# A change to a kernel

A Trainium2 kernel in raw Bass. Each change is traced through the code before it is run; then its result is given, and at the end why.

## The inputs

The reference program's inputs, by name, type and shape:

~~~text
x: float32 [4, 512, 512]
ctx_2048: float32 [4, 64, 512]
mask_BxSxS2_ff0: float32 [4, 512, 64]
g_xattn: float32 [2]
g_ffn: float32 [2]
L0_xattn_wq: float32 [512, 2048]
L0_xattn_wk: float32 [512, 512]
L0_xattn_wv: float32 [512, 512]
L0_xattn_wo: float32 [2048, 512]
L0_xattn_wk_ctx: float32 [512, 512]
L0_xattn_wv_ctx: float32 [512, 512]
L0_xattn_q_norm_w: float32 [128]
L0_xattn_k_norm_w: float32 [128]
L0_ffn_gate_w: float32 [16, 512]
L0_ffn_w_gate: float32 [16, 512, 352]
L0_ffn_w_up: float32 [16, 512, 352]
L0_ffn_w_down: float32 [16, 352, 512]
L0_ffn_sw_gate: float32 [512, 704]
L0_ffn_sw_up: float32 [512, 704]
L0_ffn_sw_down: float32 [704, 512]
L1_xattn_wq: float32 [512, 512]
L1_xattn_bq: float32 [512]
L1_xattn_wk: float32 [512, 512]
L1_xattn_bk: float32 [512]
L1_xattn_wv: float32 [512, 512]
L1_xattn_bv: float32 [512]
L1_xattn_wo: float32 [512, 512]
L1_xattn_bo: float32 [512]
L1_ffn_w1: float32 [2048, 512]
L1_ffn_g1: float32 [512]
L1_ffn_w2: float32 [2048, 512]
L1_ffn_g2: float32 [512]
L1_ffn_w3: float32 [512, 2048]
L1_ffn_g3: float32 [2048]
~~~

## The kernel

This version passes the check below. Parts that the changes do not touch are left out, as marked.

~~~python
from contextlib import ExitStack
import numpy as np
import concourse.bass as bass
from concourse import mybir
F32 = mybir.dt.float32
F32R = mybir.dt.float32r
BF16 = mybir.dt.bfloat16
F16 = mybir.dt.float16
I32 = mybir.dt.int32
ALU = mybir.AluOpType
ACT = mybir.ActivationFunctionType
AX = mybir.AxisListType
P = 128
B = 4
L = 512
D = 512
KD = D // P
NT = B * L // P
BT = L // P
T = 64
HD = 128
KVH = 4
GH = 4
KEYS = T + L
E = 16
TOPK = 4
I = 352
IS = 704
# ... lines 29 to 40 left out
class Chain:
    def __init__(self, eng, sem):
        self.eng, self.sem, self.before, self.count = eng, sem, 0, 0
    def base(self, before):
        self.before, self.count = before, 0
# ... lines 46 to 48 left out
    def order(self):
        self.eng.wait_ge(self.sem, self.before + self.count)
class Scope:
# ... lines 52 to 57 left out
    def sb(self, name, shape, dt=F32):
        return self.ctx.enter_context(self.nc.sbuf_tensor(f"{self.stage}_{name}", shape, dt))
    def ps(self, name, shape, dt=F32):
        return self.ctx.enter_context(self.nc.psum_tensor(f"{self.stage}_{name}", shape, dt))
    def sem(self, name):
        self.sems.append(self.nc.alloc_semaphore(f"{self.stage}_{name}"))
        return self.sems[-1]
def hold(eng):
    eng.nop(nofuse=True)
def mm3(pe, out, lhs_hi, lhs_lo, rhs_hi, rhs_lo, first, last):
    pe.matmul(out, lhs_hi, rhs_lo, start=first, stop=False)
    pe.matmul(out, lhs_lo, rhs_hi, start=False, stop=False)
    return pe.matmul(out, lhs_hi, rhs_hi, start=False, stop=last)
def attention0_stage(nc, x, ident, tri, gates, xT, xh, xl, next_weights, next_loaded, xn_dram, x_in, ctx_in, wq_in, wk_in, wv_in, wo_in, wkc_in, wvc_in, qw_in, kw_in, g_xattn, g_ffn,
                     consts, kctx_dram, vctx_dram, ffn_in, tern_dram, total_dram, mean):
    PE_ORDER = {"last": "W0 W1 W2 W3 R0 P0 P1 V0 R1 P2 V1 P3 V2 R2 P4 V3 R3 V4", -3: "Z0 Z1 R0 R1 R2 R3 C0 C1",
                -2: "k0 k1 q0 q1 H0 q2 q3 H1",
                -1: "k0 k1 G0 K T R q0 q1 q2 q3",
                "first": "S0 S1 k0 k1 G1 S2 R q0 S3 q1 K T q2 q3",
                0: "S0 W0 W1 S1 W2 W3 P0 k0 k1 S2 R P1 V0 q0 P2 V1 S3 P3 K V2 q1 T P4 V3 q2 V4 q3",
                1: "S0 W0 W1 S1 W2 W3 P0 k0 k1 S2 R P1 V0 S3 K q0 T V1 q1 q2 q3",
                2: "S0 W0 W1 S1 W2 W3 P0 k0 k1 S2 R P1 V0 q0 S3 P2 V1 K q1 T V2 q2 q3",
                3: "S0 W0 W1 S1 W2 W3 P0 k0 k1 S2 R P1 V0 q0 P2 V1 S3 P3 K V2 q1 T V3 q2 q3"}
# ... lines 81 to 94 stand in the diff
    BEGIN, END = -3, SLOTS + 2
# ... lines 96 to 101 stand in the diff
    AHEAD = {"S": 0, "W": -2, "k": 2, "P": -1, "V": -1, "K": 1, "T": 1, "q": 2, "R": 5}
    def steps(order, s):
        kind = s if s < 0 else "first" if s == 0 else "last" if s == SLOTS else s % BT
# ... lines 105 to 113 left out
    def bank_order(firsts):
        taken = []
        for s in range(BEGIN, END):
            for name, i in steps(PE_ORDER, s):
# ... lines 118 to 124 left out
                elif live(s, AHEAD[name]):
                    taken.append((name, s + AHEAD[name], i))
        return {use: (n % 2, taken[n - 2] if n > 1 else None) for n, use in enumerate(taken)}
    A_USE = bank_order("WkVqCG")
    TR_USE = bank_order("PKTZRH")
# ... lines 130 to 146 left out
    def tile(t):
        return t + 1
    def opened(t):
        return t + 2
    def batch(t):
        return t // BT + 1
    def head(h):
        return lambda t: GH * t + h + 1
    def turn(kt):
        return lambda t: 14 * (t // BT) + (0, 2, 5, 9)[t % BT] + kt + 1
# ... lines 157 to 160 left out
    def until(eng, sem, count, t, m):
        if m is not None:
            assert count(t) > 0
            eng.wait_ge(sem, count(t) + (count(t + PERIOD) - count(t)) * m)
        elif count(t) > 0:
            eng.wait_ge(sem, count(t))
    def keys(t):
        return T + P * (t % BT + 1)
    def par(t):
        return t // BT % 2
    with ExitStack() as ctx:
        s_ = Scope(nc, ctx, "a0")
# ... lines 173 to 175 left out
        wkvh = s_.sb("wkvh", [P, KD, 2 * HD], F32R)
        wkvl = s_.sb("wkvl", [P, KD, 2 * HD], F32R)
        cw = {n: s_.sb(f"cos_{n}", [P, BT, HD]) for n in "qk"}
        sw = {n: s_.sb(f"sin_{n}", [P, BT, 2, HD // 2]) for n in "qk"}
        kw = s_.sb("kw", [P, HD])
        causal = s_.sb("causal", [P, P], BF16)
# ... lines 182 to 199 stand in the diff
        ssc, msc, src = (s_.sb(n, [P, 2, KVH]) for n in ("ssc", "msc", "src"))
        nmax, rs, rec = (s_.sb(n, [P, 2, GH]) for n in ("nmax", "rs", "rec"))
        pw = s_.sb("pw", [P, 2, 512])
# ... lines 203 to 207 left out
        wrow = sq[:].rearrange("p h d -> p (h d)")[:, 0:2 * HD].rearrange("p (j d) -> p j d", j=2)
        ctx_raw = qa[:].rearrange("p u h d -> p (u h d)")[:, 0:2 * D].rearrange("p (t d) -> p t d", t=2)
        wkv = pw[:].rearrange("p u n -> p (u n)").rearrange("p (k a n) -> p k a n", k=KD, a=2)
        even, odd = (pr[u][:].rearrange("p h n -> p (h n)") for u in range(2))
# ... lines 212 to 224 stand in the diff
        TR = s_.ps("TR", [P, 2, 512])
        A = s_.ps("A", [P, 2, 512])
        ctx_loaded, tab_loaded, raw_loaded = s_.sem("ctx_loaded"), s_.sem("tab_loaded"), s_.sem("raw_loaded")
# ... lines 228 to 231 left out
        late_ready = s_.sem("late_ready")
        ident_loaded, causal_loaded, gates_loaded, tri_loaded = (s_.sem(n) for n in ("ident_loaded", "causal_loaded", "gates_loaded", "tri_loaded"))
        x_loaded = [s_.sem(f"x_loaded{b}") for b in range(B)]
        x_stats, x_var, x_rstd, xn_ready, xn_turned, xT_ready, gates_ready = (s_.sem(n) for n in (
            "x_stats", "x_var", "x_rstd", "xn_ready", "xn_turned", "xT_ready", "gates_ready"))
        whi_ready, wlo_ready, xhi_ready, xlo_ready = (s_.sem(n) for n in ("whi_ready", "wlo_ready", "xhi_ready", "xlo_ready"))
        s_full, o_full, wo_full, q_full, kv_full, ck_full, cv_full = (s_.sem(n) for n in (
            "s_full", "o_full", "wo_full", "q_full", "kv_full", "ck_full", "cv_full"))
# ... lines 240 to 245 stand in the diff
        ck_sq, ck_sum, ck_done, ck_ms, ck_rs, ck_ready, ck_copied, cv_copied = (s_.sem(n) for n in (
            "ck_sq", "ck_sum", "ck_done", "ck_ms", "ck_rs", "ck_ready", "ck_copied", "cv_copied"))
        ck_stored, cv_stored, ck_loaded, cv_loaded = (s_.sem(n) for n in ("ck_stored", "cv_stored", "ck_loaded", "cv_loaded"))
# ... lines 249 to 256 left out
        SPLIT = KEYS // 2
# ... lines 258 to 261 left out
            return slice(t % PERIOD * P, (t % PERIOD + 1) * P)
        def key_cols(t):
# ... lines 264 to 269 stand in the diff
                def load_pair(g, dst, first_in, second_in, sem):
                    for a, src in enumerate((first_in, second_in)):
                        sp.dma_start(dst[:, :, a], src[:, bass.ds(g * HD, HD)].rearrange("(k p) n -> p k n", p=P)).then_inc(sem, 16)
                def load_q(g):
                    sp.dma_start(raw[:], wq_in[:, bass.ds(g * GH * HD, GH * HD)].rearrange("(k p) n -> p k n", p=P)).then_inc(raw_loaded, 16)
                def load_o(g):
                    sp.dma_start(raw[:], wo_in[bass.ds(g * GH * HD, GH * HD), :].rearrange("(k p) n -> p k n", p=P)).then_inc(raw_loaded, 16)
# ... lines 277 to 283 left out
                    sp.dma_start(tern_piece(n // FFN_PIECES, n % FFN_PIECES), tern[:, n % 2]).then_inc(tern_stored[n % 2], 16)
                def load_x(b):
# ... lines 286 to 295 stand in the diff
                def store_values(c):
                    sp.wait_ge(cv_copied, c + 1)
                    sp.dma_start(vctx_dram[c * P:(c + 1) * P], vc[:, c]).then_inc(cv_stored, 16)
# ... lines 299 to 308 left out
                sp.dma_start(causal_in, consts["causal"]).then_inc(causal_loaded, 16)
                for k in range(KD):
                    sp.dma_start(wvc[k], wvc_in[k * P:(k + 1) * P]).then_inc(wvc_loaded, 16)
                sp.dma_start(graw[:, :, 0], g_xattn.partition_broadcast(P), allow_slow_non_contiguous=True).then_inc(gates_loaded, 16)
                sp.dma_start(graw[:, :, 1], g_ffn.partition_broadcast(P), allow_slow_non_contiguous=True).then_inc(gates_loaded, 16)
                for b in range(1, B):
# ... lines 315 to 322 left out
                load_piece(0)
                load_piece(1)
# ... lines 325 to 330 stand in the diff
                sp.wait_ge(cv_stored, 32)
                for s in range(SLOTS):
# ... lines 333 to 340 stand in the diff
                        if s % PERIOD == 3:
                            sp.wait_ge(wlo_ready, 8 * g)
# ... lines 343 to 363 left out
                    if s == NEXT_WEIGHTS_SLOT:
                        sp.wait_ge(xlo_ready, s + 4)
                        for j, (src, pieces) in enumerate(zip(next_weights, ([(0, IS)], [(IS // P * P, IS), (0, IS // P * P)]))):
                            for k in range(KD):
                                at = L + j * IS
                                for lo, hi in pieces:
                                    sp.dma_start(xT[:, k, at:at + hi - lo], src[k * P:(k + 1) * P, lo:hi]).then_inc(next_loaded[j][k], 16)
# ... lines 371 to 388 left out
            def _(act):
                act.wait_ge(ident_loaded, 16)
                act.activation(ident_b[:], ident[:], ACT.Copy).then_inc(half_ready, 1)
                def do(name, i, s, m):
                    if name == "z":
                        act.wait_ge(ctx_turned, i + 1)
                        act.activation(ctxT[i], TR[:, TR_USE["Z", i, 0][0]].rearrange("p (k t) -> p k t", k=KD),
                                       ACT.Copy).then_inc(ctx_copied, 1)
                    if name == "r" and s < SLOTS and row(s, 5, i) is not None:
                        t = row(s, 5, i)
                        act.wait_ge(xn_turned, t + 1)
                        act.activation(xT[:, :, tok(t)], TR[:, TR_USE["R", t, 0][0]].rearrange("p (k t) -> p k t", k=KD),
                                       ACT.Copy).then_inc(xT_ready, 1)
                    if name == "u" and (s == BEGIN or s % PERIOD == PERIOD - 3):
                        t = 0 if s == BEGIN else s + 3
                        if live(t, 0):
                            act.wait_ge(wkv_loaded, 32 * (t // PERIOD + 1))
                            until(act, kv_full, tile, t - 1, m)
                            act.activation(wkvh[:], wkv.rearrange("p k a n -> p k (a n)"), ACT.Copy).then_inc(kvh_ready, 1)
                    if name == "c":
# ... lines 409 to 411 left out
                        act.activation(csq, A[:, A_USE["C", i, 0][0]].rearrange("p (h d) -> p h d", h=KVH), ACT.Square).then_inc(ck_sq, 1)
                    if name == "h":
                        act.wait_ge(ck_turned, i + 1)
                        act.activation(kcT[:, i], TR[:, TR_USE["H", i, 0][0]].rearrange("p (h n) -> p h n", h=KVH), ACT.Copy).then_inc(ck_copied, 1)
                    if name == "d":
                        act.wait_ge(cv_full, i + 1)
                        act.activation(vc[:, i], A[:, A_USE["G", i, 0][0]], ACT.Copy).then_inc(cv_copied, 1)
# ... lines 419 to 425 stand in the diff
                    if name == "L" and s == SLOTS:
                        act.wait_ge(xT_ready, PERIOD + BT)
                        for k in (0, 2):
                            act.activation(xh[:, k:k + 2], xT[:, k:k + 2, 0:L], ACT.Copy).then_inc(xh_ready, 1)
                    if name == "w" and (s == BEGIN or s % PERIOD in (1, PERIOD - 2)):
                        part = 1 if s % PERIOD == 1 else 0
                        t = 0 if s == BEGIN else s + (2, -1)[part]
                        if live(t, 0):
                            until(act, raw_loaded, loads(part), t, m)
                            until(act, (q_full, wo_full)[part], (tile, opened)[part], t - 1, m)
                            for k in range(KD):
                                act.activation(whi[:, part, k], raw[:, k], ACT.Copy).then_inc(whi_ready, 1)
# ... lines 438 to 441 left out
                    if name == "x" and live(s, 3):
# ... lines 443 to 446 left out
                        act.activation(xch[:, t % 2], xT[:, :, tok(t)], ACT.Copy).then_inc(xhi_ready, 1)
                    if name == "e" and live(s, 0):
# ... lines 449 to 454 left out
                    if name == "n" and live(s, 0):
                        h = ACT_HEAD
                        until(act, s_rec, head(h), s, m)
                        act.activation(pr[s % 2][:, h, 0:keys(s)], pr[s % 2][:, h, 0:keys(s)], ACT.Copy,
                                       scale=rec[:, s % 2, h:h + 1]).then_inc(p_act, 1)
                    if name == "g" and live(s, -1):
                        t = s - 1
# ... lines 462 to 471 stand in the diff
                        act.activation(oth[:], A[:, A_USE["V", t, 0][0]], ACT.Copy).then_inc(o_hi, 1)
                    if name == "k" and live(s, 1):
                        t = s + 1
                        until(act, k_turned, tile, t, m)
                        act.activation(kT_hi[:, par(t), key_cols(t)], TR[:, TR_USE["K", t, 0][0], 0:P], ACT.Copy).then_inc(kT_ready, 1)
                    if name == "t" and live(s, 1):
                        t = s + 1
                        until(act, q_turned, tile, t, m)
                        act.activation(qT_hi, TR[:, TR_USE["T", t, 0][0]], ACT.Copy).then_inc(qT_ready, 1)
                    if name == "v" and live(s, 2):
                        t = s + 2
                        bank = A[:, A_USE["k", t, 0][0]]
# ... lines 484 to 491 stand in the diff
                        if t == 0:
                            act.wait_ge(tab_ready, TABLES)
                        act.activation(sq[:, 0:GH], A[:, A_USE["q", t, 0][0]].rearrange("p (h d) -> p h d", h=GH),
                                       ACT.Square).then_inc(q_sq, 1)
                walk(act, ACT_ORDER, do)
            @block.vector
# ... lines 498 to 509 stand in the diff
                        if t >= PERIOD:
                            ve.wait_ge(wo_done, SLOTS - PERIOD + t - PERIOD + 1)
# ... lines 512 to 518 left out
                    if name == "X" and row(s, 5, i) is not None:
# ... lines 520 to 526 left out
                        ve.tensor_scalar(xn[:, u], x[:, t % PERIOD], mv[:, u, 0:1], rstd[:, u:u + 1], ALU.subtract, ALU.mult).then_inc(xn_ready, 1)
                    if name == "r":
# ... lines 529 to 531 left out
                        ve.tensor_copy(xT[:, :, tok(t)], S[:, i].rearrange("p (k t) -> p k t", k=KD)).then_inc(xT_ready, 1)
                    if name == "L" and s == SLOTS + 1:
                        for n, k in enumerate((0, 2)):
                            ve.wait_ge(xh_ready, n + 1)
                            ve.tensor_tensor(xl[:, k:k + 2], xT[:, k:k + 2, 0:L], xh[:, k:k + 2].bitcast(F32), ALU.subtract).then_inc(xl_ready, 1)
                    if name == "b":
                        ve.wait_ge(kw_loaded, 16)
                        ve.tensor_scalar(kw[:], wrow[:, 1], float(np.sqrt(np.float32(HD))), None, ALU.mult).then_inc(tab_ready, 1)
                        ve.wait_ge(tab_ready, 3)
                    if name == "u":
                        ve.wait_ge(kvh_ready, 1)
                        ve.tensor_tensor(wkvl[:], wkv.rearrange("p k a n -> p k (a n)"), wkvh[:].bitcast(F32), ALU.subtract).then_inc(kvl_ready, 1)
                    if name == "w":
# ... lines 545 to 547 left out
                        ve.tensor_tensor(cw[q][:], cw["q"][:], wr.unsqueeze(1).broadcast_to([P, BT, HD]), ALU.mult).then_inc(tab_ready, 1)
                        swapped = wr.rearrange("p (s d) -> p s d", s=2)[:, ::-1, :].unsqueeze(1).broadcast_to([P, BT, 2, HD // 2])
                        ve.tensor_tensor(sw[q][:], sw["q"][:], swapped, ALU.mult).then_inc(tab_ready, 1)
                        if i == 1:
                            ve.wait_ge(causal_loaded, 16)
                            ve.tensor_copy(causal[:], causal_in).then_inc(tab_ready, 1)
                            ve.wait_ge(tab_ready, TABLES)
                    if name == "c":
                        ve.wait_ge(ck_sq, i + 1)
                        ve.tensor_reduce(ssc[:, i], csq, AX.X, ALU.add).then_inc(ck_sum, 1)
                        ve.tensor_tensor(kc[:, i], A[:, A_USE["C", i, 0][0]].rearrange("p (h d) -> p h d", h=KVH),
                                         kw[:].unsqueeze(1).broadcast_to([P, KVH, HD]), ALU.mult).then_inc(ck_done, 1)
                    if name == "M" and live(s, 0):
                        until(ve, s_full, head(i), s, m)
                        ve.tensor_reduce(nmax[:, s % 2, i:i + 1], pair(s, i), AX.X, ALU.max, negate=True).then_inc(s_max, 1)
                    if name == "j" and s == TOTAL_SLOT and i == 0:
                        ve.wait_ge(piece_used, PIECES)
                        ve.tensor_reduce(thr[:], sabs[:].rearrange("p (j o) -> p j o", j=3), AX.X, ALU.add).then_inc(total_ready, 1)
                    if name == "j" and s == TOTAL_SLOT + 1 and i == 0:
                        ve.wait_ge(total_loaded, 16)
                        ve.tensor_reduce(mean[:], pw[:, 0, 0:3 * P].rearrange("p (q j) -> p j q", j=3), AX.X, ALU.add).then_inc(mean_ready, 1)
# ... lines 569 to 574 left out
                    if name == "j" and (s, i) in TERNS:
# ... lines 576 to 583 left out
                        ve.scalar_tensor_tensor(tern[:, u], pw[:, u], thr[:, j:j + 1], below, ALU.is_gt, ALU.subtract).then_inc(piece_used, 1)
                    if name == "N" and live(s, 0):
# ... lines 586 to 588 left out
                            until(ve, s_rec, head(i), s, m)
                            ve.tensor_scalar(pr[s % 2][:, i, 0:keys(s)], pr[s % 2][:, i, 0:keys(s)], rec[:, s % 2, i:i + 1], None,
                                             ALU.mult).then_inc(p_dve, 1)
# ... lines 592 to 598 stand in the diff
                        until(ve, kT_ready, tile, t, m)
                        ve.tensor_tensor(kT_lo[:, par(t), key_cols(t)], TR[:, TR_USE["K", t, 0][0], 0:P], kT_hi[:, par(t), key_cols(t)].bitcast(F32),
                                         ALU.subtract).then_inc(kT_lo_ready, 1)
                    if name == "t" and live(s, 1) and i == 0:
                        t = s + 1
                        until(ve, qT_ready, tile, t, m)
                        ve.tensor_tensor(qT_lo, TR[:, TR_USE["T", t, 0][0]], qT_hi.bitcast(F32), ALU.subtract).then_inc(qT_lo_ready, 1)
                    if name == "D" and live(s, -2):
# ... lines 607 to 611 left out
                        ve.scalar_tensor_tensor(xi, A[:, A_USE["W", t, 0][0]], gates[:, 0:1], xi, ALU.mult, ALU.add).then_inc(wo_done, 1)
                    if name == "B" and live(s, -1):
                        t = s - 1
                        until(ve, o_hi, tile, t, m)
                        ve.tensor_tensor(otl[:], A[:, A_USE["V", t, 0][0]], oth[:].bitcast(F32), ALU.subtract).then_inc(o_lo, 1)
                    if name == "v" and live(s, 2):
                        t = s + 2
                        bank = A[:, A_USE["k", t, 0][0]]
                        until(ve, kv_act, tile, t, m)
                        ve.tensor_tensor(qa[:, t % 2, GH], bank[:, 0:HD], cw["k"][:, t % BT], ALU.mult)
                        until(ve, q_add, tile, t - 2, m)
                        ve.tensor_tensor(qb[:, t % 2, GH].rearrange("p (s d) -> p s d", s=2),
                                         bank[:, 0:HD].rearrange("p (s d) -> p s d", s=2)[:, ::-1, :],
                                         sw["k"][:, t % BT], ALU.mult).then_inc(kv_done, 1)
                    if name == "E" and live(s, 2):
# ... lines 627 to 629 left out
                        ve.tensor_reduce(ssq[:, t % 2], sq[:], AX.X, ALU.add).then_inc(q_sum, 1)
# ... lines 631 to 633 left out
                        ve.tensor_tensor(qb[:, t % 2, 0:GH].rearrange("p h (s d) -> p h s d", s=2),
                                         bank.rearrange("p (h s d) -> p h s d", h=GH, s=2)[:, :, ::-1, :],
                                         sw["q"][:, t % BT:t % BT + 1].broadcast_to([P, GH, 2, HD // 2]), ALU.mult).then_inc(q_rot, 1)
                walk(ve, DVE_ORDER, do)
            @block.gpsimd
            def _(pool):
                pool.wait_ge(tab_ready, 2)
                def do(name, i, s, m):
# ... lines 642 to 645 left out
                    if name == "w" and (s == BEGIN or s % PERIOD in (1, PERIOD - 2)):
                        part = 1 if s % PERIOD == 1 else 0
                        t = 0 if s == BEGIN else s + (2, -1)[part]
                        if live(t, 0):
                            for k in range(KD):
                                until(pool, whi_ready, chunk(part, k), t, m)
                                pool.tensor_tensor(wlo[:, part, k], raw[:, k], whi[:, part, k].bitcast(F32),
                                                   ALU.subtract).then_inc(wlo_ready, 1)
                    if name == "x" and live(s, 3):
                        t = s + 3
                        until(pool, xhi_ready, tile, t, m)
                        pool.tensor_tensor(xcl[:, t % 2], xT[:, :, tok(t)], xch[:, t % 2].bitcast(F32), ALU.subtract).then_inc(xlo_ready, 1)
# ... lines 658 to 674 left out
                    if name == "u" and s % PERIOD == PERIOD - 3:
                        t = s + 3
                        if live(t, 0):
                            pool.wait_ge(kvh_ready, t // PERIOD + 1)
                            pool.tensor_tensor(wkvl[:], wkv.rearrange("p k a n -> p k (a n)"), wkvh[:].bitcast(F32), ALU.subtract).then_inc(kvl_ready, 1)
                    if name == "c":
                        pool.wait_ge(ck_sum, i + 1)
                        pool.tensor_tensor(msc[:, i], ssc[:, i], heps[:, 0:KVH], ALU.add).then_inc(ck_ms, 1)
                        pool.wait_ge(ck_ms, i + 1)
                        pool.tensor_tensor(src[:, i], msc[:, i], mhalf[:, 0:KVH], ALU.pow).then_inc(ck_rs, 1)
                        pool.wait_ge(ck_done, i + 1)
                        pool.wait_ge(ck_rs, i + 1)
                        pool.tensor_tensor(kc[:, i], kc[:, i], src[:, i].unsqueeze(2).broadcast_to([P, KVH, HD]), ALU.mult).then_inc(ck_ready, 1)
                walk(pool, POOL_ORDER, do)
            @block.tensor
            def _(pe):
# ... lines 691 to 693 left out
                def bank_of_A(name, t, s, m):
                    bank, before = A_USE[name, t, 0]
                    if before is not None:
                        sem, count = {"W": (wo_done, tile), "V": (o_lo, tile), "q": (q_rot, tile), "k": (kv_done, tile),
                                      "C": (ck_done, tile), "G": (cv_copied, tile)}[before[0]]
                        until(pe, sem, count, before[1], m)
                    return A[:, bank]
# ... lines 701 to 707 stand in the diff
                def do(name, i, s, m):
                    if name == "Z":
                        pe.wait_ge(ctx_loaded, 16)
# ... lines 711 to 721 left out
                    if name == "G":
                        pe.wait_ge(wvc_loaded, 16 * KD)
                        bank = bank_of_A("G", i, s, m)
                        for k in range(KD):
                            last = pe.matmul(bank, ctxT[i][:, k], wvc[k], start=k == 0, stop=k == KD - 1)
                        last.then_inc(cv_full, 1)
                    if name == "H":
                        pe.wait_ge(ck_ready, i + 1)
                        bank = bank_of_TR("H", i, 0, s, m)
                        for h in range(KVH):
                            last = pe.transpose(bank[:, h * P:(h + 1) * P], kc[:, i, h], ident[:])
                        last.then_inc(ck_turned, 1)
                    if name == "R" and row(s, 5, i) is not None:
                        t = row(s, 5, i)
                        pe.wait_ge(xn_ready, t + 1)
                        if s == SLOTS:
                            pe.wait_ge(s_exp, GH * SLOTS)
# ... lines 739 to 772 left out
                    if name == "k":
# ... lines 774 to 779 left out
                        for k in (2 * i, 2 * i + 1):
                            last = mm3(pe, bank, xch[:, t % 2, k], xcl[:, t % 2, k], wkvh[:, k], wkvl[:, k], k == 0, k == KD - 1)
                        if i == 1:
                            last.then_inc(kv_full, 1)
                    if name == "q":
# ... lines 785 to 788 left out
                        last = mm3(pe, A[:, A_USE["q", t, 0][0]], xch[:, t % 2, i], xcl[:, t % 2, i], whi[:, 0, i], wlo[:, 0, i],
# ... lines 790 to 792 left out
                    if name == "P":
# ... lines 794 to 798 left out
                        for h in range(GH):
                            if last_block(t, i):
                                last = pe.transpose(bank[0:T, h * P:(h + 1) * P], pr[t % 2][:, h, i * P:i * P + T], ident[:])
                            else:
                                last = pe.transpose(bank[:, h * P:(h + 1) * P], pr[t % 2][:, h, i * P:(i + 1) * P], ident[:])
                        last.then_inc(p_turned, 1)
# ... lines 805 to 822 stand in the diff
                        pe.transpose(bank[:, 0:P], qa[:, t % 2, GH], ident[:]).then_inc(k_turned, 1)
                    if name == "T":
                        until(pe, q_ready, tile, t, m)
                        bank = bank_of_TR("T", t, 0, s, m)
                        for h in range(GH):
# ... lines 828 to 830 left out
def ffn0_front_stage(nc, x, ident, tri, gates, xT, xh, xl, w_loaded, gate_in, consts, sd_in, ex_raw, ex_loaded, ex_weights,
# ... lines 832 to 845 left out
    with ExitStack() as ctx:
# ... lines 847 to 886 left out
        DN = s.ps("DN", [P, 2, 512])
# ... lines 888 to 899 left out
        flat = lambda t: t[:].rearrange("p t e -> p (t e)")
        def late(t):
# ... lines 902 to 906 left out
        def weight_pieces():
            first = [(0, 0, slice(0, P))] + [(0, k, slice(0, IS)) for k in range(1, KD)] + [(0, 0, slice(P, IS))]
# ... lines 909 to 913 left out
        with nc.Block() as block:
            @block.sync
            def _(sp):
# ... lines 917 to 931 left out
                for i in range(NT):
                    if i == NT - BT:
                        sp.wait_ge(gu_full, NI * B)
# ... lines 935 to 952 left out
            def _(pe):
                def turn(i):
                    pe.wait_ge(xn_ready, i - BT + 1)
                    if i >= BT + 2:
                        pe.wait_ge(copied, i - BT - 1)
                    for k in range(KD):
                        last = pe.transpose(DN[:, i % 2, k * P:(k + 1) * P], ring[:, i % RING, k * P:(k + 1) * P], ident[:])
                    last.then_inc(turned, 1)
# ... lines 961 to 1313 left out
def experts_stage(nc, ident, xn_dram, y_dram, y_stored, wg_in, wu_in, wd_in, raw, loaded, ids, slot_weight, xg, gathered, eo, added, load_next,
# ... lines 1315 to 1322 left out
    with ExitStack() as ctx:
        s = Scope(nc, ctx, "e")
        whi, wlo, xgh, xgl, sil, midh, midl = homes["sbuf"]
        TR, GUP, MID, DN = homes["psum"]
# ... lines 1327 to 1357 left out
        with nc.Block() as block:
# ... lines 1359 to 1416 left out
            def _(pe):
                def turn(e):
                    pe.wait_ge(gathered[e % 2], 16 * NS * (e // 2 + 1))
                    if e >= 1:
                        pe.wait_ge(x_lo, e)
                    for t in range(NS):
                        for k in range(KD):
                            last = pe.transpose(TR[:, t, k * P:(k + 1) * P], xg[:, e % 2, t, k * P:(k + 1) * P], ident[:])
                    last.then_inc(x_turned, 1)
# ... lines 1426 to 1697 left out
def attention1_ffn1_homes(nc, kept, right, sb):
    def at_right(name, shape, dt=F32):
        return right.enter_context(nc.sbuf_tensor(name, shape, dt, side="right"))
# ... lines 1701 to 1731 left out
def attention1_ffn1_stage(nc, x, x_loaded, ident, gates, wT, sq, bq, gsw, gbo, mask, kbd, vbd, g12, g3, w12T, w3T, at, out, prefetch, homes):
    PE_ORDER = "S0 U0 P0 Q0 P1 V0 K0 T0 V1 Y0"
    ACT_ORDER = "q0 t0 i0 t1 c0 v0 k0 e0 O0"
    DVE_ORDER = "D0 o0 M0 b0 x0 N0 Y0 m0"
# ... lines 1736 to 1792 left out
    with ExitStack() as ctx:
        s_ = Scope(nc, ctx, "af")
        (cx, xq, xqT, qs, qT, p, pT, o, oq, oqT, y, floor, vbias, stats, mv, var, root, unroot, rec, sx, pm, inv, reco, so) = (homes[n] for n in (
            "cx xq xqT qs qT p pT o oq oqT y floor vbias stats mv var root unroot rec sx pm inv reco so").split())
# ... lines 1797 to 1810 left out
        p_turned, p_copied, o_full, o_ready, oq_ready, oq_turned, oq_copied, y_full, y_ready = (s_.sem(n) for n in (
# ... lines 1812 to 2064 left out
                        ve.tensor_scalar(f_xqT[:, u].rearrange("p k t -> p (k t)"), f_TB[later(TB_USE["T", s, 0])][:], BIG, None,
                                         ALU.subtract).then_inc(f_xq_copied, 1)
# ... lines 2067 to 2231 left out
def build(nc, a, consts, out):
    with ExitStack() as ctx:
        def sb(scope, name, shape, dt=F32):
            return scope.enter_context(nc.sbuf_tensor(name, shape, dt))
# ... lines 2236 to 2242 left out
        kctx_dram = nc.dram_tensor("ctx_keys", (KVH, HD, B * T), F32).ap()
        vctx_dram = nc.dram_tensor("ctx_values", (B * T, KVH * HD), F32).ap()
# ... lines 2245 to 2247 left out
        with nc.sbuf_tensor("expert_out", OUT, F32, side="right") as eo, nc.sbuf_tensor("expert_raw", RAW, F32, side="right") as raw:
            pass
        rows = ctx.enter_context(ExitStack())
        xT = rows.enter_context(nc.sbuf_tensor("xT", [P, KD, B * L], F32, side="right"))
        xh, xl = (rows.enter_context(nc.sbuf_tensor(q, [P, KD, L], F32R, side="right")) for q in ("xh", "xl"))
# ... lines 2253 to 2262 left out
        with ExitStack() as layer:
# ... lines 2264 to 2285 left out
            bridge.enter_context(nc.sbuf_tensor("expert_out_kept", OUT, F32, side="right"))
            bridge.enter_context(nc.sbuf_tensor("expert_raw_kept", RAW, F32, side="right"))
            with ExitStack() as experts:
# ... lines 2289 to 2293 left out
                psum = [experts.enter_context(nc.psum_tensor(f"e_{q}", shape, F32)) for q, shape in (
# ... lines 2295 to 2305 left out
        with ExitStack() as weights:
# ... lines 2307 to 2310 left out
            g3 = weights.enter_context(nc.sbuf_tensor("g3", [P, F1], F32, side="right"))
# ... lines 2312 to 2360 left out
~~~

## The check

Each version is built for the chip and then run in the instruction-level simulator with its race detector on. The run must end, and the outputs must be finite and agree with the reference within bounds. A version can fail by a data race, a semaphore race, a deadlock, NaN or inf, wrong values, a read of memory that it has not written, or a refusal by the build. The simulator fills memory that was never written with NaN and refuses most reads of bytes that still belong to an earlier tile.

## Change 1, to the kernel above

~~~diff
--- before.py
+++ after.py
@@ -81,14 +81,14 @@
     ACT_ORDER = {"last": "g0 g1 g2 g3 g4 o L", -3: "z0 z1 r0 r1 r2 r3 x u w c0",
                  -2: "c1 x v h0 f h1",
                  -1: "x v d0 k t r f l y",
-                 "first": "x e0 e1 v d1 r e2 n e3 k t f",
-                 0: "x e0 j0 e1 g0 j1 v e2 r g1 n g2 j2 e3 g3 k t g4 o f",
-                 1: "x e0 j0 e1 g0 j1 v u e2 r g1 n w j2 e3 k t o f",
-                 2: "w x e0 j0 e1 g0 j1 v e2 r g1 n j2 e3 g2 k t o f",
-                 3: "x e0 l j0 e1 g0 j1 v e2 r g1 n g2 j2 e3 g3 k t o f"}
-    DVE_SLOT = "M0 M1 N0 L D X l v M2 N1 N2 j0 j1 M3 N3 k t B E A"
-    DVE_ORDER = {"last": "A0 A1 X0 D X1 r0 A2 X2 r1 A3 X3 r2 r3 B", -3: "A0 A1 X0 A2 X1 A3 X2 X3 b u c0 w0 c1 w1", -2: "v A E", -1: "z v X k t E A l", "first": DVE_SLOT,
-                 0: DVE_SLOT, 1: DVE_SLOT, 2: "M0 M1 N0 L D X v M2 N1 N2 j0 M3 N3 k t j1 B E A", 3: DVE_SLOT}
+                 "first": "x e0 e1 V2 V1 v d1 r V e2 n e3 k t f",
+                 0: "x e0 j0 e1 g0 j1 v e2 r V g1 n g2 j2 e3 g3 k t g4 o f",
+                 1: "x e0 j0 e1 g0 j1 v u e2 r V g1 n w j2 e3 k t o f",
+                 2: "w x e0 j0 e1 g0 j1 v e2 r V g1 n j2 e3 g2 k t o f",
+                 3: "x e0 l j0 e1 g0 j1 v e2 r V g1 n g2 j2 e3 g3 k t o f"}
+    DVE_SLOT = "M0 M1 N0 L D G0 X l v M2 N1 G1 N2 V j0 G2 M3 G3 N3 k t j1 G4 B E A"
+    DVE_ORDER = {"last": "A0 A1 X0 D X1 r0 A2 X2 r1 A3 X3 r2 r3 B", -3: "A0 A1 X0 A2 X1 A3 X2 X3 b u c0 w0 c1 w1", -2: "v A E", -1: "v X k t E A l", "first": "M0 M1 N0 X V2 V1 v M2 N1 N2 V M3 N3 k t E A",
+                 0: DVE_SLOT, 1: DVE_SLOT, 2: "M0 M1 N0 L D G0 X v M2 N1 G1 N2 V j0 M3 G2 N3 k t j1 B E A", 3: DVE_SLOT}
     POOL_ORDER = {"last": "r0 r1 r2 r3", -3: "r0 r1 r2 r3 x w c0", -2: "x c1 r", -1: "q x r", "first": "x q p0 p1 r",
                   0: "x q p0 p1 r", 1: "x q p0 u p1 w r", 2: "w q x p0 p1 r", 3: "x q p0 p1 r"}
     SLOTS, PERIOD = KVH * B * BT, B * BT
@@ -96,6 +96,7 @@
     NEXT_WEIGHTS_SLOT = SLOTS - 5
     TABLES = 8
     NH = GH + 1
+    VRING, BLOCKS = 8, BT + 1
     ACT_HEAD, DVE_HEAD = 2, 3
     def live(s, ahead):
         return 0 <= s + ahead < SLOTS
@@ -182,18 +183,21 @@
         ident_b = s_.sb("ident_b", [P, P], BF16)
         xch = s_.sb("xch", [P, 2, KD, P], F32R)
         xcl = s_.sb("xcl", [P, 2, KD, P], F32R)
-        vf = s_.sb("vf", [P, 2, BT + 1, HD])
+        v_hi = s_.sb("v_hi", [P, VRING, HD], F32R)
+        v_raw = s_.sb("v_raw", [P, 3, HD])
+        kc_in = s_.sb("kc_in", [P, T])
         xn = s_.sb("xn", [P, 2, D])
         stats, mv = s_.sb("stats", [P, 2, 6]), s_.sb("mv", [P, 2, 2])
         veps, rstd = s_.sb("veps", [P, 2]), s_.sb("rstd", [P, 2])
         graw = s_.sb("graw", [P, 2, 2])
-        kT = s_.sb("kT", [P, 2, KEYS])
+        kT_hi = s_.sb("kT_hi", [P, 2, KEYS], F32R)
         qa = s_.sb("qa", [P, 2, NH, HD])
         qb = s_.sb("qb", [P, 2, NH, HD])
         sq = s_.sb("sq", [P, NH, HD])
-        qT = s_.sb("qT", [P, 2, GH * P])
+        qT_hi = s_.sb("qT_hi", [P, GH * P], F32R)[:]
+        late_hi = s_.sb("late_hi", [P, GH * T], F32R)[:]
         pr = [s_.sb("pr_even", [P, GH, KEYS - P]), s_.sb("pr_odd", [P, GH, KEYS])]
-        pT = s_.sb("pT", [P, 2, GH * P])
+        pT_hi = s_.sb("pT_hi", [P, 2, GH * P], F32R)
         oth = s_.sb("oth", [P, GH * P], F32R)
         otl = s_.sb("otl", [P, GH * P], F32R)
         ssq, msq, srq = (s_.sb(n, [P, 2, NH]) for n in ("ssq", "msq", "srq"))
@@ -212,13 +216,14 @@
         ctxT = [home.rearrange("p (k n) -> p k n", k=KD) for home in (even[:, 0:D], tern[:].rearrange("p u n -> p (u n)").bitcast(F32))]
         csq = even[:, 2 * D:3 * D].rearrange("p (h d) -> p h d", h=KVH)
         wkc = odd[:, 0:KD * D].rearrange("p (k n) -> p k n", k=KD)
-        wvc = (pT[:, 0], pT[:, 1], vf[:, 1, 0:KVH].rearrange("p j d -> p (j d)"), kT[:, 1, 0:D])
-        q_and_late = qT
-        kc = q_and_late[:].rearrange("p t (h d) -> p t h d", h=KVH)
-        pT_late = q_and_late[:, 1, 0:GH * T]
-        causal_in = kT[:, 0, KEYS - P:KEYS]
-        (kT_hi, qT_hi), (kT_lo, qT_lo) = ((flat[:, 0:2 * KEYS].rearrange("p (u n) -> p u n", u=2), flat[:, 2 * KEYS:2 * KEYS + GH * P])
-                                          for flat in (home[:].rearrange("p k n -> p (k n)") for home in (xh, xl)))
+        wvc = [xT[:, k, 3 * L:3 * L + D] for k in range(KD)]
+        kc = xT[:, 0:2, 2 * L:2 * L + D].rearrange("p t (h d) -> p t h d", h=KVH)
+        causal_in = xT[:, 2, 2 * L:2 * L + P]
+        of_xh, of_xl = (home[:].rearrange("p k n -> p (k n)") for home in (xh, xl))
+        pT_lo = of_xh[:, 0:2 * GH * P].rearrange("p (u n) -> p u n", u=2)
+        v_lo = of_xh[:, 2 * GH * P:2 * GH * P + VRING * HD].rearrange("p (j d) -> p j d", j=VRING)
+        kT_lo = of_xl[:, 0:2 * KEYS].rearrange("p (u n) -> p u n", u=2)
+        qT_lo, late_lo = of_xl[:, 2 * KEYS:2 * KEYS + GH * P], of_xl[:, 2 * KEYS + GH * P:2 * KEYS + GH * P + GH * T]
         kcT = odd[:, 0:2 * D].rearrange("p (t h n) -> p t h n", t=2, h=KVH)
         vc = odd[:, 2 * D:4 * D].rearrange("p (t n) -> p t n", t=2)
         S = s_.ps("S", [P, 4, 512])
@@ -240,6 +245,7 @@
         p_turned, q_turned, k_turned, ck_turned = (s_.sem(n) for n in ("p_turned", "q_turned", "k_turned", "ck_turned"))
         s_max, s_exp, s_rec, p_act, p_dve, p_pool = (s_.sem(n) for n in ("s_max", "s_exp", "s_rec", "p_act", "p_dve", "p_pool"))
         pT_ready, o_hi, o_lo, wo_done = (s_.sem(n) for n in ("pT_ready", "o_hi", "o_lo", "wo_done"))
+        pT_lo_ready, v_hi_ready, v_lo_ready = (s_.sem(n) for n in ("pT_lo_ready", "v_hi_ready", "v_lo_ready"))
         qT_ready, kT_ready = s_.sem("qT_ready"), s_.sem("kT_ready")
         qT_lo_ready, kT_lo_ready, ckT_ready, ckT_lo_ready = (s_.sem(n) for n in ("qT_lo_ready", "kT_lo_ready", "ckT_ready", "ckT_lo_ready"))
         kv_act, kv_done = s_.sem("kv_act"), s_.sem("kv_done")
@@ -264,6 +270,12 @@
             return slice(T + t % BT * P, T + (t % BT + 1) * P)
         def last_block(t, i):
             return i == t % BT + 1
+        def block_at(t, i):
+            return BLOCKS * (t // BT) + i
+        def upper_half(ap):
+            return ap.rearrange("p (h q) -> p h q", h=GH)[:, :, T:P]
+        def by_head(ap):
+            return ap.rearrange("p (h q) -> p h q", h=GH)
         with nc.Block() as block:
             @block.sync
             def _(sp):
@@ -286,10 +298,10 @@
                     sp.dma_start(x[:, b * BT:(b + 1) * BT], x_in[b].rearrange("(t p) d -> p t d", p=P)).then_inc(x_loaded[b], 16)
                 def load_keys(n):
                     rows_of = slice(n % B * T, (n % B + 1) * T)
-                    sp.dma_start(kT[:, n % 2, 0:T], kctx_dram[n // B, :, rows_of]).then_inc(ck_loaded, 16)
+                    sp.dma_start(kc_in[:], kctx_dram[n // B, :, rows_of]).then_inc(ck_loaded, 16)
                 def load_values(n):
                     rows_of = slice(n % B * T, (n % B + 1) * T)
-                    sp.dma_start(vf[0:T, n % 2, 0], vctx_dram[rows_of, n // B * HD:(n // B + 1) * HD]).then_inc(cv_loaded, 16)
+                    sp.dma_start(v_raw[0:T, BLOCKS * n % 3], vctx_dram[rows_of, n // B * HD:(n // B + 1) * HD]).then_inc(cv_loaded, 16)
                 def store_keys(c):
                     sp.wait_ge(ck_copied, c + 1)
                     sp.dma_start(kctx_dram.rearrange("h d n -> d h n")[:, :, c * P:(c + 1) * P], kcT[:, c]).then_inc(ck_stored, 16)
@@ -325,6 +337,7 @@
                 store_keys(1)
                 store_values(0)
                 sp.wait_ge(cv_stored, 16)
+                sp.wait_ge(late_ready, 1)
                 load_values(0)
                 store_values(1)
                 sp.wait_ge(ck_stored, 32)
@@ -333,8 +346,8 @@
                     g = s // PERIOD + 1
                     if s % BT == 1 and live(s, BT - 1):
                         t = batch_next(s)
-                        if t >= 2 * BT:
-                            sp.wait_ge(o_full, tile(t - BT - 1))
+                        sp.wait_ge(ckT_lo_ready, t // BT)
+                        sp.wait_ge(v_lo_ready, block_at(t, 0) - 2)
                         load_keys(t // BT)
                         load_values(t // BT)
                     if g < KVH:
@@ -419,7 +432,7 @@
                     if name == "l" and live(s, 1):
                         t = s + 1
                         act.wait_ge(ck_loaded, 16 * batch(t))
-                        act.activation(kT_hi[:, par(t), 0:T], kT[:, par(t), 0:T], ACT.Copy).then_inc(ckT_ready, 1)
+                        act.activation(kT_hi[:, par(t), 0:T], kc_in[:], ACT.Copy).then_inc(ckT_ready, 1)
                     if name == "y":
                         act.wait_ge(gates_loaded, 32)
                         act.activation(gates[:], graw[:].rearrange("p l s -> p (l s)"), ACT.Tanh).then_inc(gates_ready, 1)
@@ -462,10 +475,9 @@
                         until(act, p_turned, turn(i), t, m)
                         bank = TR[:, TR_USE["P", t, i][0]]
                         if last_block(t, i):
-                            act.activation(pT_late[0:T].rearrange("p (h q) -> p h q", h=GH), bank[0:T].rearrange("p (h q) -> p h q", h=GH)[:, :, T:P],
-                                           ACT.Copy).then_inc(pT_ready, 1)
+                            act.activation(by_head(late_hi[0:T]), upper_half(bank[0:T]), ACT.Copy).then_inc(pT_ready, 1)
                         else:
-                            act.activation(pT[:, i % 2], bank, ACT.Copy).then_inc(pT_ready, 1)
+                            act.activation(pT_hi[:, i % 2], bank, ACT.Copy).then_inc(pT_ready, 1)
                     if name == "o" and live(s, -1):
                         t = s - 1
                         until(act, o_full, tile, t, m)
@@ -484,8 +496,21 @@
                         until(act, kv_full, tile, t, m)
                         until(act, q_sum, tile, t - 1, m)
                         act.activation(sq[:, GH], bank[:, 0:HD], ACT.Square)
-                        act.activation(vf[T:P, par(t), t % BT], bank[0:T, HD:2 * HD], ACT.Copy)
-                        act.activation(vf[0:T, par(t), t % BT + 1], bank[T:P, HD:2 * HD], ACT.Copy).then_inc(kv_act, 1)
+                        j = block_at(t, t % BT)
+                        if j > 1:
+                            act.wait_ge(v_lo_ready, j - 1)
+                        act.activation(v_raw[T:P, j % 3], bank[0:T, HD:2 * HD], ACT.Copy)
+                        act.activation(v_raw[0:T, (j + 1) % 3], bank[T:P, HD:2 * HD], ACT.Copy).then_inc(kv_act, 1)
+                    if name == "V" and live(s, 2 - i):
+                        t = s + 2 - i
+                        until(act, kv_act, tile, t, m)
+                        if t % BT == 0:
+                            act.wait_ge(cv_loaded, 16 * batch(t))
+                        for block_of in (t % BT, BT) if t % BT == BT - 1 else (t % BT,):
+                            j = block_at(t, block_of)
+                            if j >= VRING:
+                                act.wait_ge(o_full, tile(BT * ((j - VRING) // BLOCKS) + BT - 1))
+                            act.activation(v_hi[:, j % VRING], v_raw[:, j % 3], ACT.Copy).then_inc(v_hi_ready, 1)
                     if name == "f" and live(s, 2):
                         t = s + 2
                         until(act, q_full, tile, t, m)
@@ -498,12 +523,26 @@
             def _(ve):
                 ve.memset(mhalf[:], -0.5).then_inc(tab_ready, 1)
                 ve.memset(heps[:], HD * 1e-6).then_inc(tab_ready, 1)
-                for u in range(2):
-                    ve.memset(vf[T:P, u, BT], 0.0).then_inc(late_ready, 1)
+                ve.memset(v_raw[:], 0.0).then_inc(late_ready, 1)
+                for late in (late_hi, late_lo):
+                    ve.memset(late[T:P].bitcast(F32), 0.0).then_inc(late_ready, 1)
                 def do(name, i, s, m):
-                    if name == "z":
-                        ve.wait_ge(ck_turned, 2)
-                        ve.memset(pT_late, 0.0).then_inc(late_ready, 1)
+                    if name == "G" and live(s, -1) and i <= (s - 1) % BT + 1:
+                        t = s - 1
+                        until(ve, pT_ready, turn(i), t, m)
+                        bank = TR[:, TR_USE["P", t, i][0]]
+                        if last_block(t, i):
+                            ve.tensor_tensor(by_head(late_lo[0:T]), upper_half(bank[0:T]), by_head(late_hi[0:T]).bitcast(F32),
+                                             ALU.subtract).then_inc(pT_lo_ready, 1)
+                        else:
+                            ve.tensor_tensor(pT_lo[:, i % 2], bank, pT_hi[:, i % 2].bitcast(F32), ALU.subtract).then_inc(pT_lo_ready, 1)
+                    if name == "V" and live(s, 2 - i):
+                        t = s + 2 - i
+                        for block_of in (t % BT, BT) if t % BT == BT - 1 else (t % BT,):
+                            j = block_at(t, block_of)
+                            ve.wait_ge(v_hi_ready, j + 1)
+                            ve.tensor_tensor(v_lo[:, j % VRING], v_raw[:, j % 3], v_hi[:, j % VRING].bitcast(F32),
+                                             ALU.subtract).then_inc(v_lo_ready, 1)
                     if name == "A" and row(s, 6, i) is not None:
                         t = row(s, 6, i)
                         u = t % 2
@@ -592,7 +631,7 @@
                     if name == "l" and live(s, 1) and (s + 1) % BT == 0:
                         t = s + 1
                         ve.wait_ge(ckT_ready, batch(t))
-                        ve.tensor_tensor(kT_lo[:, par(t), 0:T], kT[:, par(t), 0:T], kT_hi[:, par(t), 0:T].bitcast(F32),
+                        ve.tensor_tensor(kT_lo[:, par(t), 0:T], kc_in[:], kT_hi[:, par(t), 0:T].bitcast(F32),
                                          ALU.subtract).then_inc(ckT_lo_ready, 1)
                     if name == "k" and live(s, 1):
                         t = s + 1
@@ -701,7 +740,7 @@
                 def bank_of_TR(name, t, i, s, m):
                     bank, before = TR_USE[name, t, i]
                     if before is not None:
-                        sem, count = {"P": (pT_ready, turn(before[2])), "T": (qT_lo_ready, tile), "K": (kT_lo_ready, tile),
+                        sem, count = {"P": (pT_lo_ready, turn(before[2])), "T": (qT_lo_ready, tile), "K": (kT_lo_ready, tile),
                                       "Z": (ctx_copied, tile), "R": (xT_ready, tile), "H": (ck_copied, tile)}[before[0]]
                         until(pe, sem, count, before[1], m)
                     return TR[:, bank]
@@ -805,18 +844,15 @@
                     if name == "V":
                         if i == 0:
                             bank_of_A("V", t, s, m)
-                            until(pe, kv_done, tile, t + 1 if t % BT < BT - 1 else t, m)
+                            pe.wait_ge(v_lo_ready, block_at(t, t % BT + 1) + 1)
                             if t == 0:
                                 pe.wait_ge(late_ready, 3)
-                            if t % BT == 0:
-                                until(pe, cv_loaded, lambda v: 16 * batch(v), t, m)
-                        until(pe, pT_ready, turn(i), t, m)
-                        bank = A[:, A_USE["V", t, 0][0]]
+                        until(pe, pT_lo_ready, turn(i), t, m)
+                        bank, j = A[:, A_USE["V", t, 0][0]], block_at(t, i) % VRING
                         if last_block(t, i):
-                            pe.matmul(bank.rearrange("p (h q) -> p h q", h=GH)[:, :, T:P], vf[:, par(t), i],
-                                      pT_late.rearrange("p (h q) -> p h q", h=GH), start=False, stop=True).then_inc(o_full, 1)
+                            mm3(pe, upper_half(bank), v_hi[:, j], v_lo[:, j], by_head(late_hi), by_head(late_lo), False, True).then_inc(o_full, 1)
                         else:
-                            pe.matmul(bank, vf[:, par(t), i], pT[:, i % 2], start=i == 0, stop=False)
+                            mm3(pe, bank, v_hi[:, j], v_lo[:, j], pT_hi[:, i % 2], pT_lo[:, i % 2], i == 0, False)
                     if name == "K":
                         until(pe, q_ready, tile, t, m)
                         bank = bank_of_TR("K", t, 0, s, m)
~~~

### Trace

1. Hunks in order.
- Orders: ACT gains V, V1 and V2. DVE gains G0..G4, V, V1 and V2 and loses `z`, with a new "first" string. DVE "last" keeps its text.
- Constants: `VRING, BLOCKS = 8, BT + 1`.
- Buffers: `vf`, `kT`, `qT`, `pT` go. `v_hi`, `v_raw`, `kc_in`, `kT_hi`, `qT_hi`, `late_hi`, `pT_hi` come.
- Views: `wvc`, `kc`, `causal_in` move into `xT`. `pT_lo`, `v_lo` lie in `xh`; `kT_lo`, `qT_lo`, `late_lo` in `xl`.
- Semaphores: `pT_lo_ready`, `v_hi_ready`, `v_lo_ready`. Helpers `block_at`, `upper_half`, `by_head`.
- SP: loads go to `kc_in` and `v_raw`, with new waits.
- ACT: `l`, `g`, `v` retargeted, `V` added.
- DVE: three memsets, `G` and `V` added, `l` retargeted.
- PE: TR bank release by `pT_lo_ready`; V becomes `mm3`.

2. Space, per partition. Added: 4096 + 1536 + 256 + 4608 + 2048 + 1024 + 4096 = 17664 bytes. Removed: 5120 + 4608 + 4096 + 4096 = 17920 bytes. The stage shrinks by 256 bytes. In `xh` the views take 1024 + 1024 = 2048 elements, exactly KD*L. In `xl` they take 1152 + 512 + 256 = 1920 of 2048. Both fit.

3. Do the startup views in `xT` meet the token writes? `kc` and `causal_in` start at column 1024, which is tile 8; `wvc` starts at column 1536, tile 12. PE turns R0..R3 at slot -3 and then one R per slot from -1, with `row(s, 5, i)`, so tile 8 is turned near slot 3 and tile 12 near slot 7. H1 reads `kc` at slot -2 and G1 reads `wvc` at slot 0, earlier on PE, and the xT copy waits `xn_turned`. The body of `row` is left out, but the slots leave room. The removed `z` wait on `ck_turned` guarded the old sharing of `kc` with `pT_late`, which no longer exists.

4. The ring of three in `v_raw`. Tile 0 has j = 0 and writes slot 0 upper and slot 1 lower; tile 1 writes slot 1 upper and slot 2 lower; neither waits. Tile 2, j = 2, writes slot 2 upper and slot 0 lower after `act.wait_ge(v_lo_ready, j - 1)`, value 1, so block 0 has been split. In general slot (j+1)%3 held block j-2, which is covered by the count j-1.
For batch n, the DMA into slot 5n%3 waits `block_at(t, 0) - 2` = 5n-2, which covers block 5n-3, the former owner. ACT V waits `cv_loaded` at 16n+16 before reading block 5n. Closed.

5. The upper half of block 4 in a batch is not rewritten: slot 4%3 = 1 still holds block 1's upper half. Does that spoil the sum? `late_hi[T:P]` and `late_lo[T:P]` are memset to zero, and the stale values are finite, so every product is zero.
ACT's first writes into `v_raw` against the DVE memset: they wait `kv_full`, and the matmuls behind it use `wkvl`, written by DVE `u` after the memset. The Trainium skill gives VectorE's queue as strict FIFO. The PE wait `late_ready, 3` matches one plus two memsets.

6. The ring of eight. j = 8 is block 3 of batch 1, tile 7, split at slot 5. Its wait is `o_full` at tile(3) = 4, met by PE in slot 4. j = 13 waits tile(7) = 8, met in slot 8, and is needed in slot 9. `v_lo` follows through `v_hi_ready >= j + 1`, so its slots are equally free.

7. First slot. ACT runs `x e0 e1 V2 V1 v`: tiles 0, 1, then the kv of tile 2, whose wait of 1 is supplied by DVE `V2`. DVE runs `M0 M1 N0 X V2 V1 v`; V2 waits `v_hi_ready` 1, which ACT gives after e1, which needs only M0 and M1. `load_values(0)` precedes `store_values(1)`, so ACT's `cv_loaded` wait does not depend on d1 later in the same string. No cycle.

8. Middle slots, pairing G with P. Slot 4, tile 3: PE has P0, P1, P2, P3, P4; DVE_SLOT has G0..G4. P1 waits on P0's bank if R is between them; G0 and ACT g0 release it. DVE has G2 before M3, and PE has P2 before S3; G3 follows M3, and P3 follows S3. G4 comes after `t`, and P4 after T. Slot 6, tile 5, needs i up to 2, and its string has G0, G1, G2. These slots drain.

9. The last slot, s = SLOTS = 64, t = 63. PE "last" is `W0 W1 W2 W3 R0 P0 P1 V0 R1 P2 V1 P3 V2 R2 P4 V3 R3 V4`. ACT "last" has g0..g4. Who does G0..G4 for tile 63? DVE "last" reads `A0 A1 X0 D X1 r0 A2 X2 r1 A3 X3 r2 r3 B`: no G at all.
Each G acts on t = s - 1 under `live(s, -1)`. At s = 63 it serves tile 62. At s = 65, kind 1, `live(65, -1)` tests 64 < 64 and is false. So no DVE `G` step ever handles tile 63.

10. Follow the counts. `turn(kt)` at t = 63 is 14*15 + 9 + kt + 1 = 220 + kt. Through tile 62, G has incremented `pT_lo_ready` 14*15 + 2 + 3 + 4 = 219 times. The only increments of that semaphore are the two in DVE `G`. PE V0 does `until(pe, pT_lo_ready, turn(i), t, m)`, a wait for 220, and the count stops at 219. If a P of this tile needs a bank whose previous user is another P of it, `bank_of_TR` blocks there earlier.

11. Could another engine advance matters? PE is in order, so V4 and its `o_full` increment never issue. ACT `o` waits `o_full` at 64. DVE `B` waits `o_hi`, which comes from ACT `o`, so DVE also stops at the end of "last". ACT `L` is behind `o` and never starts. Every chain returns to the missing 220th increment. The body of `steps` is left out, but the ACT string lists g0..g4 explicitly for this same slot, and the printed DVE string has nothing to stand for G.

12. Remaining places. `mm3` takes float32r operands into fp32 PSUM, with `start` set only for i = 0's first matmul. The accumulation over `upper_half(bank)` continues the same group. ACT `L` overwriting `pT_lo` and `v_lo` in `xh` sits behind `o`, hence behind `o_full` of the final tile, so no race would arise there.

13. Weighing. The rings, memsets and views close in steps 2 to 8. The fault in steps 9 to 11 is certain on every schedule: the final tile's low parts of the transposed probabilities are never made, and PE waits for 220 with 219 delivered. The forecast is a hang in slot 64.

Verdict before the run: it deadlocks (chance of passing: 4 in 100).

### Result

The version deadlocked.

~~~text
DeadlockException: Deadlock detected!
simulate(): machine quiescent with 18 timeline(s) still parked — deadlock:
  Core 0: PE is stuck at I-14878 (Matmult, kernel.py:68): a0_pT_lo_ready (Sem162) is 219 
~~~

## Trying a fix

Steps 9 to 11 found this fault. The message's PE wait on `a0_pT_lo_ready`, stopped at 219, is the count of step 10; the cut message omits the wanted value. The `"last"` string of `DVE_ORDER` must supply the five missing `G` steps.

~~~diff
--- before.py
+++ after.py
@@ -88,5 +88,5 @@
                  3: "x e0 l j0 e1 g0 j1 v e2 r V g1 n g2 j2 e3 g3 k t o f"}
     DVE_SLOT = "M0 M1 N0 L D G0 X l v M2 N1 G1 N2 V j0 G2 M3 G3 N3 k t j1 G4 B E A"
-    DVE_ORDER = {"last": "A0 A1 X0 D X1 r0 A2 X2 r1 A3 X3 r2 r3 B", -3: "A0 A1 X0 A2 X1 A3 X2 X3 b u c0 w0 c1 w1", -2: "v A E", -1: "v X k t E A l", "first": "M0 M1 N0 X V2 V1 v M2 N1 N2 V M3 N3 k t E A",
+    DVE_ORDER = {"last": "A0 A1 X0 D X1 G0 r0 A2 X2 G1 r1 G2 A3 X3 G3 r2 G4 r3 B", -3: "A0 A1 X0 A2 X1 A3 X2 X3 b u c0 w0 c1 w1", -2: "v A E", -1: "v X k t E A l", "first": "M0 M1 N0 X V2 V1 v M2 N1 N2 V M3 N3 k t E A",
                  0: DVE_SLOT, 1: DVE_SLOT, 2: "M0 M1 N0 L D G0 X v M2 N1 G1 N2 V j0 M3 G2 N3 k t j1 B E A", 3: DVE_SLOT}
     POOL_ORDER = {"last": "r0 r1 r2 r3", -3: "r0 r1 r2 r3 x w c0", -2: "x c1 r", -1: "q x r", "first": "x q p0 p1 r",
~~~

The count reaches 224. `G0` precedes `r1`, since `R1` follows `V0`; `G2` precedes `r2`, since `R2` follows `V2`; `G3` precedes `r3`, since `R3` follows `V3`; and `G4` precedes `B`. `X0` stays before `G0`, because `P0` follows `R0`. No buffer or semaphore is added. The risks are a left-out wait in `X` or `A`, or a fault after slot 64 that the hang hid; both look small. Chance of passing: 85 in 100.

The patched version passed the check.

The pass bears out the cause: with `G0` to `G4` in "last" the run ends and every checked value agrees, and no second fault shows in the simulator; the patched version was not run on a chip. The patch cures the fault and gives up no part of the change. The exact places of the five steps were not tested one by one, and the forecast leaves open the left-out waits in `X` and `A`.

## Why change 1 failed

The rule comes from the code: PE's V step waits for `pT_lo_ready` at `turn(i)`, so every tile needs its own G steps on DVE, in the slot after the tile's own. For the final tile that slot is the drain slot, where the order is "last".

Before the change V waited for `pT_ready`, which ACT's g raises, and ACT's "last" has `g0 g1 g2 g3 g4`. The hi parts were provided for and the lo parts forgotten.

A chip would hang too (not run): the Trainium skill's page on debugging hangs names unsatisfiable semaphore waits as a cause.

The trace in hindsight. The forecast of the trace was right. Steps 9 and 10 decided it: no G in "last", and 219 delivered against 220 wanted.

Step 11 places the other engines too late. It says "DVE also stops at the end of "last"" through B, but PE stalls at V0 before R1 and P2. ACT therefore parks at g2, whose wait `turn(2)` is 222, and never reaches `o`. DVE likely parks at r1, which copies `S[:, 1]`; that wait is left out.

Step 10's doubt about an earlier stop in `bank_of_TR` is settled by the message's line 68, counted in the listing: it is the first matmul of `mm3`, here V0's. The word Matmult alone would not settle it, since a PE transpose is a matmul too.

Steps 3, 5, 7 and 9 lean partly on left-out bodies. The pass of the patched version supports the closings of steps 2 to 8 in the simulator only.

To carry over. When a change moves a consumer's wait to a new semaphore raised by a new step in hand-written per-slot orders, check that the strings together give that step to every tile that the consumer waits for, the drain slot included, and compare the last wait with the total of increments. A string may leave out a step whose guard is live if another string makes up for it in time: `V` is live in slots -2 and -1 and absent there, and `V2` and `V1` in "first" serve those tiles.
